# Rescheduling of the FFN weight loads and transposes, and a one-step shift of the attention score stage

A Trainium2 kernel in raw Bass, reviewed for correctness before it was run.

## The reference

~~~python
import numpy as np
import jax
import jax.numpy as jnp
def _softmax(x, axis=-1):
    return jax.nn.softmax(x, axis=axis)
def _gelu(x):
    return jax.nn.gelu(x, approximate=True)
def _silu(x):
    return jax.nn.silu(x)
def _sigmoid(x):
    return jax.nn.sigmoid(x)
def _layernorm(x, axis=-1, eps=1e-05):
    m = jnp.mean(x, axis=axis, keepdims=True)
    v = jnp.var(x, axis=axis, keepdims=True)
    return (x - m) / jnp.sqrt(v + eps)
def _scatter_add(tgt, idx, src, axis=0):
    return tgt.at[idx].add(src)
def _segment_sum(src, seg, n):
    return jax.ops.segment_sum(src, seg, n)
kernel_name = 'mk_perceiver_d1_seqx_r8_eab2a7'
def setup_inputs(seed: int=0):
    np.random.seed(seed)
    _w = jnp.asarray
    def _rec_inputs():
        import jax
        import jax.numpy as jnp
        _rk = jax.random.key(seed)
        x = -7.109e-05 + 0.9999 * jax.random.normal(jax.random.fold_in(_rk, 1), (1, 128, 512), jnp.float32)
        _lenS = 128 - jax.random.randint(jax.random.fold_in(_rk, 7), (1,), 0, max(1, 128 // 4) + 1, jnp.int32)
        _lenS2 = 2048 - jax.random.randint(jax.random.fold_in(_rk, 8), (1,), 0, max(1, 2048 // 4) + 1, jnp.int32)
        _ctx_4096P = jax.random.normal(jax.random.fold_in(_rk, 11), (1, 16, 512), jnp.float32)
        _ctx_4096c = jax.random.dirichlet(jax.random.fold_in(_rk, 511), 0.3 * jnp.ones((16,), jnp.float32), (1, 2048))
        _ctx_4096t = jnp.einsum('bsk,bkd->bsd', _ctx_4096c, _ctx_4096P)
        _ctx_4096t = _ctx_4096t * jax.lax.rsqrt(jnp.mean(jnp.square(_ctx_4096t)) + 1e-12) * 0.953939
        ctx_4096 = -0.00010331 + 0.999899 * (_ctx_4096t + 0.3 * jax.random.normal(jax.random.fold_in(_rk, 611), (1, 2048, 512), jnp.float32))
        return (x, ctx_4096)
    x, ctx_4096 = _rec_inputs()
    def _L0_xattn_setup():
        import jax, jax.numpy as jnp
        import numpy as np
        key = jax.random.key(seed)
        k1, k2 = jax.random.split(key)
        B, Lq, Lk, D = (16, 128, 256, 512)
        query = jax.random.normal(k1, (B, Lq, D), dtype=jnp.float32)
        key_t = jax.random.normal(k2, (B, Lk, D), dtype=jnp.float32)
        return {'query': query, 'key': key_t}
    _L0_xattn_all = _L0_xattn_setup()
    _L0_xattn_in = {k: v for k, v in _L0_xattn_all.items() if k in ()}
    del _L0_xattn_all
    def _L0_attn_setup():
        import jax, jax.numpy as jnp
        import numpy as np
        B, S, EMB = (2, 256, 512)
        NHEADS, KVHEADS, HEAD_D = (32, 8, 128)
        SPLITS = (NHEADS * HEAD_D, KVHEADS * HEAD_D, KVHEADS * HEAD_D)
        key = jax.random.key(seed)
        k1, k2, k3 = jax.random.split(key, 3)
        q = jax.random.normal(k1, (B, S, EMB), dtype=jnp.float32)
        w_qkv = jax.random.normal(k2, (sum(SPLITS), EMB), dtype=jnp.float32) * 0.02
        w_dense = jax.random.normal(k3, (EMB, NHEADS * HEAD_D), dtype=jnp.float32) * 0.02
        return {'q': q, 'w_qkv': w_qkv, 'w_dense': w_dense}
    _L0_attn_all = _L0_attn_setup()
    _L0_attn_in = {k: v for k, v in _L0_attn_all.items() if k in ('w_qkv', 'w_dense')}
    del _L0_attn_all
    def _L0_ffn_setup():
        import jax, jax.numpy as jnp
        import numpy as np
        HD, M = (512, 1792)
        key = jax.random.key(seed)
        k_x, k_g, k_u, k_d = jax.random.split(key, 4)
        scale = 1.0 / np.sqrt(HD)
        x = jax.random.normal(k_x, (4, 256, HD), dtype=jnp.float16)
        W_gate = jax.random.normal(k_g, (M, HD), dtype=jnp.float16) * jnp.float16(scale)
        W_up = jax.random.normal(k_u, (M, HD), dtype=jnp.float16) * jnp.float16(scale)
        W_down = jax.random.normal(k_d, (HD, M), dtype=jnp.float16) * jnp.float16(1.0 / np.sqrt(M))
        return {'x': x, 'W_gate': W_gate, 'W_up': W_up, 'W_down': W_down}
    _L0_ffn_all = _L0_ffn_setup()
    _L0_ffn_in = {k: v for k, v in _L0_ffn_all.items() if k in ('W_gate', 'W_up', 'W_down')}
    del _L0_ffn_all
    return {'x': x, 'ctx_4096': ctx_4096, 'L0_attn_w_qkv': _L0_attn_in['w_qkv'], 'L0_attn_w_dense': _L0_attn_in['w_dense'], 'L0_ffn_W_gate': _L0_ffn_in['W_gate'], 'L0_ffn_W_up': _L0_ffn_in['W_up'], 'L0_ffn_W_down': _L0_ffn_in['W_down']}
def reference(x, ctx_4096, L0_attn_w_qkv, L0_attn_w_dense, L0_ffn_W_gate, L0_ffn_W_up, L0_ffn_W_down):
    import jax
    import jax.numpy as jnp
    def _L0_xattn_ref(query, key):
        import jax, jax.numpy as jnp
        import numpy as np
        a = jnp.einsum('bqd,bkd->bqk', query, key)
        e = jax.nn.softmax(a, axis=-1)
        c = jnp.einsum('bqk,bkd->bqd', e, key)
        return c
    def _L0_attn_ref(q, w_qkv, w_dense):
        import jax, jax.numpy as jnp
        import numpy as np
        B, S, EMB = (2, 256, 512)
        NHEADS, KVHEADS, HEAD_D = (32, 8, 128)
        SPLITS = (NHEADS * HEAD_D, KVHEADS * HEAD_D, KVHEADS * HEAD_D)
        Bq, Sq, _ = q.shape
        qkv = q @ w_qkv.T
        qs, ks, vs = jnp.split(qkv, np.cumsum(SPLITS)[:-1], axis=-1)
        G = NHEADS // KVHEADS
        qh = qs.reshape(Bq, Sq, KVHEADS, G, HEAD_D)
        kh = ks.reshape(Bq, Sq, KVHEADS, HEAD_D)
        vh = vs.reshape(Bq, Sq, KVHEADS, HEAD_D)
        scale = 1.0 / jnp.sqrt(jnp.float32(HEAD_D))
        scores = jnp.einsum('bskgd,btkd->bkgst', qh, kh) * scale
        causal = jnp.tril(jnp.ones((Sq, Sq), dtype=bool))
        scores = jnp.where(causal, scores, jnp.finfo(scores.dtype).min)
        probs = jax.nn.softmax(scores, axis=-1)
        attn = jnp.einsum('bkgst,btkd->bskgd', probs, vh)
        attn = attn.reshape(Bq, Sq, NHEADS * HEAD_D)
        return attn @ w_dense.T
    def _L0_ffn_ref(x, W_gate, W_up, W_down):
        import jax, jax.numpy as jnp
        import numpy as np
        HD, M = (512, 1792)
        gate = jnp.einsum('bsh,mh->bsm', x, W_gate)
        up = jnp.einsum('bsh,mh->bsm', x, W_up)
        h = jax.nn.silu(gate) * up
        out = jnp.einsum('bsm,hm->bsh', h, W_down)
        return out
    x = x + _L0_xattn_ref(_layernorm(x, axis=-1), ctx_4096)
    x = x + _L0_attn_ref(_layernorm(x, axis=-1), L0_attn_w_qkv, L0_attn_w_dense)
    x = x + _L0_ffn_ref(_layernorm(x, axis=-1), L0_ffn_W_gate, L0_ffn_W_up, L0_ffn_W_down)
    return x
_drawn_inputs = setup_inputs
def setup_inputs(seed=0):
    import zlib
    import numpy as np
    out = dict(_drawn_inputs(seed))
    spreads = {}
    factors = {}
    for name, (base, spread) in spreads.items():
        noise = np.random.default_rng([zlib.crc32(name.encode()), seed]).standard_normal(out[name].shape)
        drawn = base * np.exp(spread * noise) if base else spread * noise
        out[name] = jnp.asarray(drawn.astype(out[name].dtype))
    for name, factor in factors.items():
        out[name] = (out[name] * factor).astype(out[name].dtype)
    return out
~~~

## The kernel before

This version passed the check below.

~~~python
from contextlib import ExitStack
import concourse.bass as bass
from concourse import mybir
ALU = mybir.AluOpType
ACT = mybir.ActivationFunctionType
AX_X = mybir.AxisListType.X
F32 = mybir.dt.float32
F32R = mybir.dt.float32r
F16 = mybir.dt.float16
BF16 = mybir.dt.bfloat16
U32 = mybir.dt.uint32
P = 128
TB = 4
RAW_SLOTS = 6
EARLY_SLOTS = 3
AHEAD = 4
WT_SLOTS = 14
TP_BANKS = 3
ATT_SLOTS = 4
LEAD = 3
EPS = 1e-5
MASKED = -1e30
def plan_blocks(n_ctx, n_kv, n_q):
    blocks = [("ctx", i) for i in range(n_ctx)]
    blocks += [("k", i) for i in range(n_kv)] + [("v", i) for i in range(n_kv)]
    blocks += [("q", g) for g in range(AHEAD)]
    for g in range(AHEAD, n_q):
        blocks += [("dense", g - AHEAD), ("q", g)]
    return blocks + [("dense", g) for g in range(n_q - AHEAD, n_q)]
def perceiver_layer_kernel(nc: bass.Bass, x, ctx_in, w_qkv, w_dense, w_gate, w_up, w_down, out):
    _, S, D = x.shape
    SK = ctx_in.shape[1]
    HD = w_dense.shape[1]
    M = w_gate.shape[0]
    DH = 128
    KVD = (w_qkv.shape[0] - HD) // 2
    KVH = KVD // DH
    G = HD // KVD
    BW = TB * P
    assert S == P and D == BW and G == TB and SK % BW == 0 and M % (4 * 64) == 0
    SCALE = float(DH) ** -0.5
    NCTX, NKV, NQ = SK // BW, KVD // BW, HD // BW
    BLOCKS = plan_blocks(NCTX, NKV, NQ)
    NB = len(BLOCKS)
    EARLY_BLOCKS = RAW_SLOTS + EARLY_SLOTS
    NU = NB * TB
    last_unit = {k: b * TB + TB - 1 for b, k in enumerate(BLOCKS)}
    PC_IN = D // 4 // 64
    PC_DN = M // 4 // 64
    JG, JD = M // 32, D // 32
    NF = -(-PC_DN // 2)
    with ExitStack() as ctx:
        def sb(name, shape, dt=F32):
            return ctx.enter_context(nc.sbuf_tensor(name, shape, dt))
        def sem(name):
            return ctx.enter_context(nc.semaphore(name))
        raw = sb("raw", [P, RAW_SLOTS, TB, BW])
        wt_hi = sb("wt_hi", [P, WT_SLOTS, BW], F32R)
        wt_lo = sb("wt_lo", [P, WT_SLOTS, BW], F32R)
        ffn_wt = sb("ffn_wt", [P, 3, M * 2])
        x_sb = sb("x_sb", [P, D])
        x1_sb = sb("x1_sb", [P, D])
        xn_sb = sb("xn_sb", [P, D])
        xT_hi = sb("xT_hi", [P, TB, P], F32R)
        xT_lo = sb("xT_lo", [P, TB, P], F32R)
        kT_hi = sb("kT_hi", [P, KVH, P], F32R)
        kT_lo = sb("kT_lo", [P, KVH, P], F32R)
        v_hi = sb("v_hi", [P, KVH, P], F32R)
        v_lo = sb("v_lo", [P, KVH, P], F32R)
        qk_sb = sb("qk_sb", [P, BW])
        qT_hi = sb("qT_hi", [P, G * P], F32R)
        qT_lo = sb("qT_lo", [P, G * P], F32R)
        p_sb = sb("p_sb", [P, G, P])
        pn_sb = sb("pn_sb", [P, G, P])
        pT_hi = sb("pT_hi", [P, G * P], F32R)
        pT_lo = sb("pT_lo", [P, G * P], F32R)
        aT_hi = sb("aT_hi", [P, ATT_SLOTS, G, P], F32R)
        aT_lo = sb("aT_lo", [P, ATT_SLOTS, G, P], F32R)
        ident = sb("ident", [P, P])
        ident_b = sb("ident_b", [P, P], BF16)
        mask = sb("mask", [P, G, P], BF16)
        stats = sb("stats", [P, 3, 6])
        mv = sb("mv", [P, 3, 2])
        rstd = sb("rstd", [P, 3])
        var_eps = sb("var_eps", [P, 3])
        minus_half = sb("minus_half", [P, 1])
        x_max = sb("x_max", [P, NCTX])
        x_negmax = sb("x_negmax", [P, 2])
        x_sum = sb("x_sum", [P, NCTX])
        x_tot = sb("x_tot", [P, 2])
        s_max = sb("s_max", [P, NQ, G])
        s_negmax = sb("s_negmax", [P, NQ, G])
        s_sum = sb("s_sum", [P, NQ, G])
        s_inv = sb("s_inv", [P, NQ, G])
        flat = ffn_wt[:].rearrange("p a b -> p (a b)")
        xp_sb = flat[:, 0:SK].rearrange("p (b n) -> p b n", b=NCTX)
        xpT_sb = flat[:, SK:2 * SK].rearrange("p (b n) -> p b n", b=NCTX)
        early = flat[:, 2 * SK:2 * SK + EARLY_SLOTS * TB * BW].rearrange("p (s t n) -> p s t n", s=EARLY_SLOTS, t=TB)
        def raw_slot(b):
            if b < EARLY_BLOCKS:
                return b, (raw[:, b] if b < RAW_SLOTS else early[:, b - RAW_SLOTS]), None
            s = (b - EARLY_BLOCKS) % RAW_SLOTS
            return s, raw[:, s], (b - EARLY_BLOCKS if b < EARLY_BLOCKS + RAW_SLOTS else b - RAW_SLOTS)
        def raw_count(b):
            before = raw_slot(b)[2]
            return (0 if b == 0 else 16) if before is None else 16 + raw_count(before)
        GROW = M * 2
        area = raw[:].rearrange("p s t n -> p (s t n)")
        down_at = ((NB - 6 - EARLY_BLOCKS) % RAW_SLOTS) * TB * BW
        down_raw = area[:, down_at:down_at + GROW]
        taken = [0]
        def carve(n, dt=F32):
            words = n if dt == F32 else n // 2
            if taken[0] == down_at:
                taken[0] += GROW
            assert taken[0] + words <= down_at or taken[0] >= down_at + GROW
            v = area[:, taken[0]:taken[0] + words]
            taken[0] += words
            return v if dt == F32 else v.bitcast(dt)
        x2_sb = carve(D)
        x3T_hi = carve(TB * P, F16).rearrange("p (c t) -> p c t", c=TB)
        x3T_lo = carve(TB * P, F16).rearrange("p (c t) -> p c t", c=TB)
        silu_sb = [carve(BW) for _ in range(NF)]
        h_sb = [carve(BW) for _ in range(NF)]
        hT_rest = silu_sb
        hT_hi = [carve(BW, BF16) for _ in range(NF)]
        hT_mid = [carve(BW, BF16) for _ in range(NF)]
        hT_lo = [carve(BW, BF16) for _ in range(NF)]
        out_sb = carve(D)
        bank = [ctx.enter_context(nc.psum_tensor(f"bank{i}", [P, BW], F32)) for i in range(8)]
        tp = bank[0:TP_BANKS]
        x_scores = bank[3:3 + NCTX]
        x_out = bank[7]
        scores, xpose, att_out, dense = bank[4:8]
        def proj_bank(n):
            return dense if n % 2 and n < 2 * NKV + AHEAD else bank[3]
        raw_landed = [sem(f"raw_landed{i}") for i in range(EARLY_BLOCKS)]
        ctx0_landed = [sem(f"ctx0_landed{c}") for c in range(TB)]
        x_landed = sem("x_landed")
        ffn_landed = [sem(f"ffn_landed{i}") for i in range(3)]
        out_stored = sem("out_stored")
        consts_ready = sem("consts_ready")
        unit_transposed = sem("unit_transposed")
        hi_ready = sem("hi_ready")
        lo_ready = sem("lo_ready")
        unit_used = sem("unit_used")
        var_ready = sem("var_ready")
        rstd_ready = sem("rstd_ready")
        norm_ready = sem("norm_ready")
        xpose_ready = sem("xpose_ready")
        xpose_hi_ready = sem("xpose_hi_ready")
        xpose_lo_ready = sem("xpose_lo_ready")
        x_negmax_ready = sem("x_negmax_ready")
        x_exp_ready = sem("x_exp_ready")
        x_pT_ready = sem("x_pT_ready")
        x_pT_copied = sem("x_pT_copied")
        x_pv_done = sem("x_pv_done")
        qk_copied = sem("qk_copied")
        v_hi_ready = sem("v_hi_ready")
        v_lo_ready = sem("v_lo_ready")
        scored = sem("scored")
        negmax_ready = sem("negmax_ready")
        exp_ready = sem("exp_ready")
        inv_ready = sem("inv_ready")
        probs_ready = sem("probs_ready")
        pT_ready = sem("pT_ready")
        pT_hi_ready = sem("pT_hi_ready")
        pT_lo_ready = sem("pT_lo_ready")
        att_ready = sem("att_ready")
        aT_hi_ready = sem("aT_hi_ready")
        aT_lo_ready = sem("aT_lo_ready")
        dve_done = sem("dve_done")
        ffn_wt_ready = [sem(f"ffn_wt_ready{i}") for i in range(3)]
        gate_ready = sem("gate_ready")
        up_ready = sem("up_ready")
        silu_ready = sem("silu_ready")
        h_ready = sem("h_ready")
        hT_ready = sem("hT_ready")
        hT_hi_ready = sem("hT_hi_ready")
        rest_ready = sem("rest_ready")
        hT_mid_ready = sem("hT_mid_ready")
        hT_lo_ready = sem("hT_lo_ready")
        down_done = sem("down_done")
        result_ready = sem("result_ready")
        def block_src(kind, i):
            if kind == "dense":
                return w_dense[:, i * BW:(i + 1) * BW].rearrange("(t p) n -> p t n", p=P)
            rows = {"ctx": ctx_in[0], "q": w_qkv[0:HD], "k": w_qkv[HD:HD + KVD], "v": w_qkv[HD + KVD:]}[kind]
            return rows[i * BW:(i + 1) * BW].rearrange("(t p) n -> p t n", p=P)
        ffn_raw = [ffn_wt[:, 1, :], ffn_wt[:, 2, :], down_raw]
        ffn_dram = [w_gate, w_up, w_down]
        ffn_pc = [PC_IN, PC_IN, PC_DN]
        ffn_j = [JG, JG, JD]
        ffn_step_j = [512 // (32 * pc) for pc in ffn_pc]
        ffn_ops = [j // s for j, s in zip(ffn_j, ffn_step_j)]
        def ffn_view(w, part):
            return ffn_wt[:, w, :].bitcast(F16).rearrange("p (c n h) -> p c n h", c=ffn_pc[w], h=2)[part]
        PROJ = [k for k in BLOCKS if k[0] in "kvq"]
        QK = [k for k in PROJ if k[0] != "v"]
        COPY, XPOSE, SCORE, INVERSE, PROBS, VALUES = range(6)
        when = {}
        for k in PROJ:
            when[k, COPY], when[k, XPOSE] = last_unit[k] + 1, last_unit[k] + 2
            if k[0] == "q":
                before = ("q", k[1] - 1)
                if k[1] > 0:
                    when[k, XPOSE] = max(when[k, XPOSE], when[before, SCORE] + 1)
                    when[k, COPY] = max(when[k, COPY], when[before, XPOSE] + 1)
                when[k, SCORE] = when[k, XPOSE] + 2
                if k[1] > 0:
                    when[k, SCORE] = max(when[k, SCORE], when[before, PROBS] + 1)
                when[k, INVERSE] = when[k, SCORE] + 2
                when[k, PROBS] = when[k, SCORE] + 5
                when[k, VALUES] = when[k, PROBS] + 2
        X_AHEAD = NCTX * TB + LEAD + 2
        KV_AHEAD = (NCTX + NKV) * TB
        PV_AHEAD = KV_AHEAD + TP_BANKS
        STEPS = range(NCTX * TB, NU)
        N_LN = 2
        def due(step, stage):
            return [k for k in PROJ if when.get((k, stage)) == step]
        ffn_at = {}
        for n in range(ffn_ops[0]):
            ffn_at[TB * 12 + 3 * n] = (0, n)
        for n in range(ffn_ops[1]):
            ffn_at[TB * 17 + 3 * n] = (1, n)
        GATE_AT, UP_AT = 14, 17
        groups = [min(2, PC_DN - 2 * f) for f in range(NF)]
        gate_bank = [bank[i] for i in (0, 2, 4, 0)]
        up_bank = [bank[i] for i in (1, 3, 6, 1)]
        hT_bank = [bank[i] for i in (5, 2, 5, 2)]
        block = ctx.enter_context(nc.Block())
        @block.sync
        def _(sp):
            sp.dma_start(x_sb[:], x[0]).then_inc(x_landed, 16)
            def load_ffn(w):
                pc = ffn_pc[w]
                dst = ffn_raw[w].bitcast(F16).rearrange("p (j d) -> p j d", j=ffn_j[w])
                for i in range(4):
                    src = ffn_dram[w][:, i * pc * 64:(i + 1) * pc * 64].rearrange("(j b) d -> b j d", b=32)
                    sp.dma_start(dst[32 * i:32 * i + 32], src).then_inc(ffn_landed[w], 16)
            for b, (kind, i) in enumerate(BLOCKS):
                slot, dst, old = raw_slot(b)
                if old is not None and BLOCKS[old][0] == "ctx":
                    sp.wait_ge(x_pv_done, old + 1)
                elif old is not None:
                    sp.wait_ge(unit_transposed, TB * (old + 1))
                if b == GATE_AT:
                    sp.wait_ge(x_pv_done, NCTX)
                    sp.wait_ge(unit_transposed, TB * EARLY_BLOCKS)
                    load_ffn(0)
                if b == UP_AT:
                    load_ffn(1)
                if b == NB - 2:
                    sp.wait_ge(unit_transposed, TB * (NB - 4))
                    load_ffn(2)
                src = block_src(kind, i)
                if b == 0:
                    for c in range(TB):
                        s = slice(c * P, (c + 1) * P)
                        sp.dma_start(dst[:, :, s], src[:, :, s]).then_inc(ctx0_landed[c], 16)
                else:
                    sp.dma_start(dst, src).then_inc(raw_landed[slot], 16)
            sp.wait_ge(result_ready, 1)
            sp.dma_start(out[0], out_sb).then_inc(out_stored, 16)
            sp.wait_ge(out_stored, 16)
        CONSTS = 7
        @block.gpsimd
        def _(pool):
            def inverse_root(k):
                pool.wait_ge(var_ready, k + 1)
                nc.gpsimd.tensor_tensor(rstd[:, k:k + 1], var_eps[:, k:k + 1], minus_half[:],
                                        ALU.pow).then_inc(rstd_ready, 1)
            nc.gpsimd.memset(minus_half[:], -0.5).then_inc(consts_ready, 1)
            nc.gpsimd.memset(ident[:], 0.0).then_inc(consts_ready, 1)
            nc.gpsimd.memset(ident_b[:], 0.0).then_inc(consts_ready, 1)
            nc.gpsimd.memset(mask[:], 0.0).then_inc(consts_ready, 1)
            pool.wait_ge(consts_ready, 4)
            for m in (ident, ident_b):
                nc.gpsimd.affine_select(out=m[:], in_=m[:], compare_op=ALU.not_equal, fill=1.0, base=0,
                                        pattern=[[-1, P]], channel_multiplier=1).then_inc(consts_ready, 1)
            nc.gpsimd.affine_select(out=mask[:], in_=mask[:], compare_op=ALU.is_ge, fill=MASKED, base=0,
                                    pattern=[[0, G], [-1, P]], channel_multiplier=1).then_inc(consts_ready, 1)
            inverse_root(0)
            inverse_root(1)
            for g in range(NQ):
                pool.wait_ge(inv_ready, g + 1)
                if g >= 1:
                    pool.wait_ge(pT_ready, g)
                nc.gpsimd.tensor_tensor(pn_sb[:], p_sb[:], s_inv[:, g, :].unsqueeze(2).to_broadcast([P, G, P]),
                                        ALU.mult).then_inc(probs_ready, 1)
            inverse_root(2)
        @block.tensor
        def _(pe):
            done = [0]
            def transposes_to(n):
                for u in range(done[0], min(n, NU)):
                    b, c = divmod(u, TB)
                    slot, src, _ = raw_slot(b)
                    if b == 0:
                        pe.wait_ge(ctx0_landed[c], 16)
                    elif c == 0:
                        pe.wait_ge(raw_landed[slot], raw_count(b))
                    if u >= TP_BANKS:
                        pe.wait_ge(lo_ready, u - TP_BANKS + 1)
                    for t in range(TB):
                        last = nc.tensor.transpose(tp[u % TP_BANKS][:, t * P:(t + 1) * P],
                                                   src[:, t, c * P:(c + 1) * P], ident[:])
                    last.then_inc(unit_transposed, 1)
                done[0] = max(done[0], min(n, NU))
            def transpose4(dst, tile_of, signal):
                for t in range(TB):
                    last = nc.tensor.transpose(dst[:, t * P:(t + 1) * P], tile_of(t), ident[:])
                last.then_inc(signal, 1)
            def left(n):
                kind, i = PROJ[n]
                if kind == "v":
                    pe.wait_ge(v_lo_ready, i + 1)
                else:
                    pe.wait_ge(qk_copied, QK.index(PROJ[n]) + 1)
            def product(u):
                b, c = divmod(u, TB)
                kind, i = BLOCKS[b]
                first, final = c == 0, c == TB - 1
                if kind == "dense":
                    hi, lo, dst = aT_hi[:, i % ATT_SLOTS, c, :], aT_lo[:, i % ATT_SLOTS, c, :], dense
                    first, final = first and i == 0, final and i == NQ - 1
                    if c == 0:
                        pe.wait_ge(aT_lo_ready, i + 1)
                    if first:
                        left(2 * NKV + AHEAD - 1)
                elif kind == "ctx":
                    hi, lo, dst = xT_hi[:, c, :], xT_lo[:, c, :], x_scores[i]
                    if u == 0:
                        pe.wait_ge(xpose_lo_ready, 1)
                else:
                    n = PROJ.index((kind, i))
                    hi, lo, dst = xT_hi[:, c, :], xT_lo[:, c, :], proj_bank(n)
                    if c == 0 and n == 0:
                        pe.wait_ge(xpose_lo_ready, 2)
                    elif c == 0 and n >= 2:
                        left(n - 1 if proj_bank(n) is proj_bank(n - 1) else n - 2)
                pe.wait_ge(lo_ready, u + 1)
                w_hi, w_lo = wt_hi[:, u % WT_SLOTS, :], wt_lo[:, u % WT_SLOTS, :]
                nc.tensor.matmul(dst[:], hi, w_hi, start=first, stop=False)
                nc.tensor.matmul(dst[:], hi, w_lo, start=False, stop=False)
                nc.tensor.matmul(dst[:], lo, w_hi, start=False, stop=final).then_inc(unit_used, 1)
            pe.wait_ge(consts_ready, CONSTS)
            transposes_to(1)
            pe.wait_ge(norm_ready, 1)
            transpose4(bank[7], lambda t: xn_sb[:, t * P:(t + 1) * P], xpose_ready)
            for u in range(NCTX * TB):
                transposes_to(u + LEAD + 1)
                product(u)
            transposes_to(X_AHEAD)
            for b in range(NCTX):
                pe.wait_ge(x_exp_ready, b + 1)
                transpose4(x_scores[b], lambda t: xp_sb[:, b, t * P:(t + 1) * P], x_pT_ready)
            for b in range(NCTX):
                pe.wait_ge(x_pT_copied, b + 1)
                for t in range(TB):
                    mm = nc.tensor.matmul(x_out[:], xpT_sb[:, b, t * P:(t + 1) * P], raw[:, b, t, :],
                                          start=(b == 0 and t == 0), stop=(b == NCTX - 1 and t == TB - 1))
                mm.then_inc(x_pv_done, 1)
                if b == 0:
                    transposes_to(KV_AHEAD)
            transposes_to(PV_AHEAD)
            pe.wait_ge(norm_ready, 2)
            transpose4(xpose, lambda t: xn_sb[:, t * P:(t + 1) * P], xpose_ready)
            def transpose_qk(j):
                pe.wait_ge(qk_copied, j + 1)
                pe.wait_ge(xpose_lo_ready, N_LN + j)
                transpose4(xpose, lambda t: qk_sb[:, t * P:(t + 1) * P], xpose_ready)
            def score(g):
                pe.wait_ge(xpose_lo_ready, N_LN + NKV + g + 1)
                if g >= 1:
                    pe.wait_ge(pT_lo_ready, g)
                nc.tensor.matmul(scores[:], ident_b[:], mask[:].rearrange("p g t -> p (g t)"),
                                 start=True, stop=False)
                for h in range(G):
                    s = slice(h * P, (h + 1) * P)
                    nc.tensor.matmul(scores[:, s], qT_hi[:, s], kT_hi[:, g, :], start=False, stop=False)
                    nc.tensor.matmul(scores[:, s], qT_hi[:, s], kT_lo[:, g, :], start=False, stop=False)
                    mm = nc.tensor.matmul(scores[:, s], qT_lo[:, s], kT_hi[:, g, :], start=False,
                                          stop=(h == G - 1))
                mm.then_inc(scored, 1)
            def transpose_probs(g):
                pe.wait_ge(probs_ready, g + 1)
                transpose4(scores, lambda t: pn_sb[:, t, :], pT_ready)
            def values(g):
                pe.wait_ge(pT_lo_ready, g + 1)
                if g == 0:
                    pe.wait_ge(v_lo_ready, NKV)
                else:
                    pe.wait_ge(aT_lo_ready, g)
                nc.tensor.matmul(att_out[:], v_hi[:, g, :], pT_hi[:], start=True, stop=False)
                nc.tensor.matmul(att_out[:], v_hi[:, g, :], pT_lo[:], start=False, stop=False)
                nc.tensor.matmul(att_out[:], v_lo[:, g, :], pT_hi[:], start=False, stop=True).then_inc(att_ready, 1)
            for step in STEPS:
                transposes_to(step + LEAD + 1)
                for kind, i in due(step, XPOSE):
                    if kind != "v":
                        transpose_qk(QK.index((kind, i)))
                for kind, i in due(step, SCORE):
                    if kind == "q":
                        score(i)
                for kind, i in due(step, PROBS):
                    if kind == "q":
                        transpose_probs(i)
                for kind, i in due(step, VALUES):
                    if kind == "q":
                        values(i)
                product(step)
            pe.wait_ge(norm_ready, 3)
            transpose4(xpose, lambda t: xn_sb[:, t * P:(t + 1) * P], xpose_ready)
            def gate_up(f):
                n = 64 * groups[f]
                if f == 0:
                    pe.wait_ge(xpose_lo_ready, N_LN + len(QK) + 1)
                    for w in range(2):
                        pe.wait_ge(ffn_wt_ready[w], ffn_ops[w])
                if f == NF - 1:
                    pe.wait_ge(h_ready, 1)
                for w, dst, signal in ((0, gate_bank[f], gate_ready), (1, up_bank[f], up_ready)):
                    view = ffn_wt[:, w, :].bitcast(F16).rearrange("p (c i m h) -> p c i m h", c=PC_IN, i=4, h=2)
                    for c in range(TB):
                        mv_w = view[:, c // 2, :, 128 * f:128 * f + n, c % 2]
                        o = dst[:, 0:4 * n].rearrange("p (i m) -> p i m", i=4)
                        nc.tensor.matmul(o, x3T_hi[:, c, :], mv_w, start=(c == 0), stop=False)
                        mm = nc.tensor.matmul(o, x3T_lo[:, c, :], mv_w, start=False, stop=(c == TB - 1))
                    mm.then_inc(signal, 1)
            def transpose_h(f):
                pe.wait_ge(h_ready, f + 1)
                if f >= 2:
                    pe.wait_ge(rest_ready, f - 1)
                for t in range(2 * groups[f]):
                    last = nc.tensor.transpose(hT_bank[f][:, t * P:(t + 1) * P], h_sb[f][:, t * P:(t + 1) * P], ident[:])
                last.then_inc(hT_ready, 1)
            def down(f):
                if f == 0:
                    pe.wait_ge(ffn_wt_ready[2], ffn_ops[2])
                pe.wait_ge(hT_lo_ready, f + 1)
                view = ffn_wt[:, 2, :].bitcast(F16).rearrange("p (c n h) -> p c h n", c=PC_DN, h=2)
                for t in range(2 * groups[f]):
                    w = view[:, 2 * f + t // 2, t % 2, :]
                    for k, part in enumerate((hT_hi, hT_mid, hT_lo)):
                        mm = nc.tensor.matmul(x_out[:], part[f][:, t * P:(t + 1) * P], w,
                                              start=(f == 0 and t == 0 and k == 0),
                                              stop=(f == NF - 1 and t == 2 * groups[f] - 1 and k == 2))
                if f == NF - 1:
                    mm.then_inc(down_done, 1)
            for f in range(NF + 2):
                if f < NF:
                    gate_up(f)
                if 1 <= f <= NF:
                    transpose_h(f - 1)
                if f >= 2:
                    down(f - 2)
        @block.scalar
        def _(act):
            done = [0]
            def highs_to(n):
                for u in range(done[0], min(n, NU)):
                    act.wait_ge(unit_transposed, u + 1)
                    if u >= WT_SLOTS:
                        act.wait_ge(unit_used, u - WT_SLOTS + 1)
                    nc.scalar.activation(wt_hi[:, u % WT_SLOTS, :], tp[u % TP_BANKS][:], ACT.Copy).then_inc(hi_ready, 1)
                done[0] = max(done[0], min(n, NU))
            highs_to(1)
            act.wait_ge(xpose_ready, 1)
            nc.scalar.activation(xT_hi[:].rearrange("p c t -> p (c t)"), bank[7][:], ACT.Copy).then_inc(xpose_hi_ready, 1)
            for u in range(NCTX * TB):
                highs_to(u + LEAD + 1)
            highs_to(X_AHEAD)
            act.wait_ge(x_negmax_ready, 1)
            for b in range(NCTX):
                nc.scalar.activation(xp_sb[:, b, :], x_scores[b][:], ACT.Exp, bias=x_negmax[:, 0:1],
                                     accum_out=x_sum[:, b:b + 1]).then_inc(x_exp_ready, 1)
            highs_to(PV_AHEAD)
            act.wait_ge(xpose_ready, 2)
            nc.scalar.activation(xT_hi[:].rearrange("p c t -> p (c t)"), xpose[:], ACT.Copy).then_inc(xpose_hi_ready, 1)
            for step in STEPS:
                highs_to(step + LEAD + 1)
                for kind, i in due(step, COPY):
                    act.wait_ge(unit_used, last_unit[kind, i] + 1)
                    src = proj_bank(PROJ.index((kind, i)))
                    if kind == "v":
                        nc.scalar.activation(v_hi[:, TB * i:TB * i + TB, :].rearrange("p h e -> p (h e)"), src[:],
                                             ACT.Copy).then_inc(v_hi_ready, 1)
                    else:
                        j = QK.index((kind, i))
                        act.wait_ge(xpose_ready, N_LN + j)
                        nc.scalar.activation(qk_sb[:], src[:], ACT.Copy).then_inc(qk_copied, 1)
                for kind, i in due(step, XPOSE):
                    if kind == "v":
                        continue
                    act.wait_ge(xpose_ready, N_LN + QK.index((kind, i)) + 1)
                    if kind == "k":
                        hi = kT_hi[:, TB * i:TB * i + TB, :].rearrange("p h t -> p (h t)")
                    else:
                        hi = qT_hi[:]
                        if i >= 1:
                            act.wait_ge(scored, i)
                    nc.scalar.activation(hi, xpose[:], ACT.Copy).then_inc(xpose_hi_ready, 1)
                for kind, i in due(step, SCORE):
                    if kind != "q":
                        continue
                    act.wait_ge(negmax_ready, i + 1)
                    if i >= 1:
                        act.wait_ge(probs_ready, i)
                    for h in range(G):
                        nc.scalar.activation(p_sb[:, h, :], scores[:, h * P:(h + 1) * P], ACT.Exp,
                                             bias=s_negmax[:, i, h:h + 1], scale=SCALE,
                                             accum_out=s_sum[:, i, h:h + 1]).then_inc(exp_ready, 1)
                for kind, i in due(step, PROBS):
                    if kind != "q":
                        continue
                    act.wait_ge(pT_ready, i + 1)
                    if i >= 1:
                        act.wait_ge(att_ready, i)
                    nc.scalar.activation(pT_hi[:], scores[:], ACT.Copy).then_inc(pT_hi_ready, 1)
                for kind, i in due(step, VALUES):
                    if kind != "q":
                        continue
                    act.wait_ge(att_ready, i + 1)
                    if i >= ATT_SLOTS:
                        act.wait_ge(unit_used, last_unit["dense", i - ATT_SLOTS] + 1)
                    nc.scalar.activation(aT_hi[:, i % ATT_SLOTS].rearrange("p h t -> p (h t)"), att_out[:],
                                         ACT.Copy).then_inc(aT_hi_ready, 1)
            act.wait_ge(xpose_ready, N_LN + len(QK) + 1)
            act.wait_ge(unit_transposed, NU)
            nc.scalar.activation(x3T_hi.rearrange("p c t -> p (c t)"), xpose[:], ACT.Copy).then_inc(xpose_hi_ready, 1)
            for f in range(NF + 1):
                if f < NF:
                    n = 256 * groups[f]
                    act.wait_ge(gate_ready, f + 1)
                    nc.scalar.activation(silu_sb[f][:, 0:n], gate_bank[f][:, 0:n], ACT.Silu).then_inc(silu_ready, 1)
                if f >= 1:
                    n = 256 * groups[f - 1]
                    act.wait_ge(hT_ready, f)
                    nc.scalar.activation(hT_hi[f - 1][:, 0:n], hT_bank[f - 1][:, 0:n], ACT.Copy).then_inc(hT_hi_ready, 1)
                    act.wait_ge(rest_ready, f)
                    nc.scalar.activation(hT_mid[f - 1][:, 0:n], hT_rest[f - 1][:, 0:n], ACT.Copy)\
                        .then_inc(hT_mid_ready, 1)
        @block.vector
        def _(dve):
            chain = [0]
            def link(ins):
                chain[0] += 1
                ins.then_inc(dve_done, 1)
                dve.wait_ge(dve_done, chain[0])
            done = [0]
            def lows_to(n):
                for u in range(done[0], min(n, NU)):
                    dve.wait_ge(hi_ready, u + 1)
                    nc.vector.tensor_tensor(wt_lo[:, u % WT_SLOTS, :], tp[u % TP_BANKS][:],
                                            wt_hi[:, u % WT_SLOTS, :].bitcast(F32), ALU.subtract).then_inc(lo_ready, 1)
                done[0] = max(done[0], min(n, NU))
            def paired(v, c):
                return v.rearrange("p (i c a h) -> p c h i a", i=4, c=c, h=2)
            def chunked(v, c):
                return v.rearrange("p (c h i a) -> p c h i a", c=c, h=2, i=4)
            def norm(k, src):
                link(nc.vector.bn_stats(stats[:, k, :], src))
                link(nc.vector.bn_aggr(mv[:, k, :], stats[:, k, :]))
                nc.vector.tensor_scalar(var_eps[:, k:k + 1], mv[:, k, 1:2], EPS, None, ALU.add).then_inc(var_ready, 1)
                dve.wait_ge(rstd_ready, k + 1)
                parts = [(xn_sb[:], src)]
                if k == 2:
                    parts = [(chunked(xn_sb[:], PC_IN)[:, c], paired(src, PC_IN)[:, c]) for c in range(PC_IN)]
                for dst, part in parts:
                    last = nc.vector.tensor_scalar(dst, part, mv[:, k, 0:1], rstd[:, k:k + 1], ALU.subtract, ALU.mult)
                last.then_inc(norm_ready, 1)
            def ffn_transpose(w, n):
                if n == 0:
                    dve.wait_ge(ffn_landed[w], 64)
                    if w >= 1:
                        dve.wait_ge(ffn_wt_ready[w - 1], ffn_ops[w - 1])
                j0, j1 = n * ffn_step_j[w], (n + 1) * ffn_step_j[w]
                pc = ffn_pc[w]
                src = ffn_raw[w].bitcast(U32)[:, j0 * pc * 32:j1 * pc * 32]
                dst = ffn_wt[:, w, :].bitcast(U32).rearrange("p (c j b) -> p j c b", c=pc, b=32)[:, j0:j1]
                nc.vector.transpose(dst, src.rearrange("p (j c a) -> p j c a", c=pc, a=32)).then_inc(ffn_wt_ready[w], 1)
            dve.wait_ge(x_landed, 16)
            norm(0, x_sb[:])
            lows_to(1)
            dve.wait_ge(xpose_hi_ready, 1)
            nc.vector.tensor_tensor(xT_lo[:].rearrange("p c t -> p (c t)"), bank[7][:],
                                    xT_hi[:].rearrange("p c t -> p (c t)").bitcast(F32),
                                    ALU.subtract).then_inc(xpose_lo_ready, 1)
            for u in range(NCTX * TB):
                lows_to(u + LEAD + 1)
                if u % TB == TB - 1:
                    b = u // TB
                    dve.wait_ge(unit_used, u + 1)
                    nc.vector.tensor_reduce(x_max[:, b:b + 1], x_scores[b][:], AX_X, ALU.max).then_inc(dve_done, 1)
                    chain[0] += 1
            dve.wait_ge(dve_done, chain[0])
            link(nc.vector.tensor_reduce(x_negmax[:, 1:2], x_max[:], AX_X, ALU.max))
            nc.vector.tensor_scalar(x_negmax[:, 0:1], x_negmax[:, 1:2], -1.0, None, ALU.mult).then_inc(x_negmax_ready, 1)
            lows_to(X_AHEAD)
            for b in range(NCTX):
                dve.wait_ge(x_pT_ready, b + 1)
                nc.vector.tensor_copy(xpT_sb[:, b, :], x_scores[b][:]).then_inc(x_pT_copied, 1)
            link(nc.vector.tensor_reduce(x_tot[:, 0:1], x_sum[:], AX_X, ALU.add))
            link(nc.vector.reciprocal(x_tot[:, 1:2], x_tot[:, 0:1]))
            lows_to(KV_AHEAD)
            dve.wait_ge(x_pv_done, NCTX)
            link(nc.vector.scalar_tensor_tensor(out=x1_sb[:], in0=x_out[:], scalar=x_tot[:, 1:2], in1=x_sb[:],
                                                op0=ALU.mult, op1=ALU.add))
            norm(1, x1_sb[:])
            lows_to(PV_AHEAD)
            dve.wait_ge(xpose_hi_ready, 2)
            nc.vector.tensor_tensor(xT_lo[:].rearrange("p c t -> p (c t)"), xpose[:],
                                    xT_hi[:].rearrange("p c t -> p (c t)").bitcast(F32),
                                    ALU.subtract).then_inc(xpose_lo_ready, 1)
            for step in STEPS:
                lows_to(step + LEAD + 1)
                for kind, i in due(step, COPY):
                    if kind == "v":
                        dve.wait_ge(v_hi_ready, i + 1)
                        s = slice(TB * i, TB * i + TB)
                        nc.vector.tensor_tensor(v_lo[:, s, :].rearrange("p h e -> p (h e)"),
                                                proj_bank(PROJ.index((kind, i)))[:],
                                                v_hi[:, s, :].rearrange("p h e -> p (h e)").bitcast(F32),
                                                ALU.subtract).then_inc(v_lo_ready, 1)
                for kind, i in due(step, XPOSE):
                    if kind == "v":
                        continue
                    dve.wait_ge(xpose_hi_ready, N_LN + QK.index((kind, i)) + 1)
                    if kind == "k":
                        s = slice(TB * i, TB * i + TB)
                        lo, hi = (v[:, s, :].rearrange("p h t -> p (h t)") for v in (kT_lo, kT_hi))
                    else:
                        lo, hi = qT_lo[:], qT_hi[:]
                    nc.vector.tensor_tensor(lo, xpose[:], hi.bitcast(F32), ALU.subtract).then_inc(xpose_lo_ready, 1)
                for kind, i in due(step, SCORE):
                    if kind != "q":
                        continue
                    dve.wait_ge(scored, i + 1)
                    link(nc.vector.tensor_reduce(s_max[:, i, :], scores[:].rearrange("p (g t) -> p g t", g=G),
                                                 AX_X, ALU.max))
                    nc.vector.tensor_scalar(s_negmax[:, i, :], s_max[:, i, :], -SCALE, None,
                                            ALU.mult).then_inc(negmax_ready, 1)
                if step in ffn_at:
                    ffn_transpose(*ffn_at[step])
                for kind, i in due(step, INVERSE):
                    if kind != "q":
                        continue
                    dve.wait_ge(exp_ready, G * (i + 1))
                    nc.vector.reciprocal(s_inv[:, i, :], s_sum[:, i, :]).then_inc(inv_ready, 1)
                for kind, i in due(step, PROBS):
                    if kind != "q":
                        continue
                    dve.wait_ge(pT_hi_ready, i + 1)
                    nc.vector.tensor_tensor(pT_lo[:], scores[:], pT_hi[:].bitcast(F32), ALU.subtract)\
                        .then_inc(pT_lo_ready, 1)
                for kind, i in due(step, VALUES):
                    if kind != "q":
                        continue
                    dve.wait_ge(aT_hi_ready, i + 1)
                    nc.vector.tensor_tensor(aT_lo[:, i % ATT_SLOTS].rearrange("p h t -> p (h t)"), att_out[:],
                                            aT_hi[:, i % ATT_SLOTS].rearrange("p h t -> p (h t)").bitcast(F32),
                                            ALU.subtract).then_inc(aT_lo_ready, 1)
            for n in range(ffn_ops[2]):
                ffn_transpose(2, n)
            dve.wait_ge(unit_used, NU)
            link(nc.vector.tensor_tensor(x2_sb, dense[:], x1_sb[:], ALU.add))
            norm(2, x2_sb)
            dve.wait_ge(xpose_hi_ready, N_LN + len(QK) + 1)
            nc.vector.tensor_tensor(x3T_lo.rearrange("p c t -> p (c t)"), xpose[:],
                                    x3T_hi.rearrange("p c t -> p (c t)"), ALU.subtract).then_inc(xpose_lo_ready, 1)
            for f in range(NF + 1):
                if f < NF:
                    n = 256 * groups[f]
                    dve.wait_ge(silu_ready, f + 1)
                    dve.wait_ge(up_ready, f + 1)
                    c = groups[f]
                    for k in range(c):
                        last = nc.vector.tensor_tensor(chunked(h_sb[f][:, 0:n], c)[:, k],
                                                       paired(up_bank[f][:, 0:n], c)[:, k],
                                                       paired(silu_sb[f][:, 0:n], c)[:, k], ALU.mult)
                    last.then_inc(h_ready, 1)
                if f >= 1:
                    n = 256 * groups[f - 1]
                    dve.wait_ge(hT_hi_ready, f)
                    nc.vector.tensor_tensor(hT_rest[f - 1][:, 0:n], hT_bank[f - 1][:, 0:n], hT_hi[f - 1][:, 0:n],
                                            ALU.subtract).then_inc(rest_ready, 1)
                    dve.wait_ge(hT_mid_ready, f)
                    nc.vector.tensor_tensor(hT_lo[f - 1][:, 0:n], hT_rest[f - 1][:, 0:n], hT_mid[f - 1][:, 0:n],
                                            ALU.subtract).then_inc(hT_lo_ready, 1)
            dve.wait_ge(down_done, 1)
            nc.vector.tensor_tensor(out_sb, x_out[:], x2_sb, ALU.add).then_inc(result_ready, 1)
_INS = ["x", "ctx_4096", "L0_attn_w_qkv", "L0_attn_w_dense", "L0_ffn_W_gate", "L0_ffn_W_up", "L0_ffn_W_down"]
def kernel(**inputs):
    import numpy as np
    import concourse.bacc as bacc
    from concourse.bass_utils import run_bass_kernel_spmd
    nc = bacc.Bacc("TRN2", target_bir_lowering=False, num_devices=1)
    arrays, args = {}, []
    for name in _INS:
        a = np.ascontiguousarray(inputs[name])
        arrays[f"in_{name}"] = a
        args.append(nc.dram_tensor(f"in_{name}", a.shape, mybir.dt.from_np(a.dtype), kind="ExternalInput").ap())
    out = nc.dram_tensor("out", inputs["x"].shape, F32, kind="ExternalOutput").ap()
    perceiver_layer_kernel(nc, *args, out)
    r = run_bass_kernel_spmd(nc, [arrays], core_ids=[0])
    return r.results[0]["out"]
~~~

## The change

The change smooths the tail of the fused layer. Gate and up weight loads are split into quarters and slipped between the block loads from block 15 on, and the down weights load after the last block, so that FFN traffic no longer holds up the attention weights. The vector engine does the gate and up transposes late in the step loop, and the down transposes after the third normalised input is ready, where they overlap the gate and up matmuls. Each query's score stage moves one step later to leave more slack after its transpose.

~~~diff
--- before.py
+++ after.py
@@ -205,9 +205,9 @@
                 before = ("q", k[1] - 1)
                 if k[1] > 0:
                     when[k, XPOSE] = max(when[k, XPOSE], when[before, SCORE] + 1)
                     when[k, COPY] = max(when[k, COPY], when[before, XPOSE] + 1)
-                when[k, SCORE] = when[k, XPOSE] + 2
+                when[k, SCORE] = when[k, XPOSE] + 3
                 if k[1] > 0:
                     when[k, SCORE] = max(when[k, SCORE], when[before, PROBS] + 1)
                 when[k, INVERSE] = when[k, SCORE] + 2
                 when[k, PROBS] = when[k, SCORE] + 5
@@ -218,50 +218,42 @@
         STEPS = range(NCTX * TB, NU)
         N_LN = 2
         def due(step, stage):
             return [k for k in PROJ if when.get((k, stage)) == step]
-        ffn_at = {}
-        for n in range(ffn_ops[0]):
-            ffn_at[TB * 12 + 3 * n] = (0, n)
-        for n in range(ffn_ops[1]):
-            ffn_at[TB * 17 + 3 * n] = (1, n)
-        GATE_AT, UP_AT = 14, 17
+        ffn_at = {TB * (NB - 5) + n: (0, n) for n in range(ffn_ops[0])}
+        ffn_at |= {TB * (NB - 3) + n: (1, n) for n in range(ffn_ops[1])}
+        FFN_AT = EARLY_BLOCKS + RAW_SLOTS
         groups = [min(2, PC_DN - 2 * f) for f in range(NF)]
         gate_bank = [bank[i] for i in (0, 2, 4, 0)]
         up_bank = [bank[i] for i in (1, 3, 6, 1)]
         hT_bank = [bank[i] for i in (5, 2, 5, 2)]
         block = ctx.enter_context(nc.Block())
         @block.sync
         def _(sp):
             sp.dma_start(x_sb[:], x[0]).then_inc(x_landed, 16)
-            def load_ffn(w):
+            def load_ffn(w, i):
                 pc = ffn_pc[w]
                 dst = ffn_raw[w].bitcast(F16).rearrange("p (j d) -> p j d", j=ffn_j[w])
-                for i in range(4):
-                    src = ffn_dram[w][:, i * pc * 64:(i + 1) * pc * 64].rearrange("(j b) d -> b j d", b=32)
-                    sp.dma_start(dst[32 * i:32 * i + 32], src).then_inc(ffn_landed[w], 16)
+                src = ffn_dram[w][:, i * pc * 64:(i + 1) * pc * 64].rearrange("(j b) d -> b j d", b=32)
+                sp.dma_start(dst[32 * i:32 * i + 32], src).then_inc(ffn_landed[w], 16)
             for b, (kind, i) in enumerate(BLOCKS):
                 slot, dst, old = raw_slot(b)
                 if old is not None and BLOCKS[old][0] == "ctx":
                     sp.wait_ge(x_pv_done, old + 1)
                 elif old is not None:
                     sp.wait_ge(unit_transposed, TB * (old + 1))
-                if b == GATE_AT:
-                    sp.wait_ge(x_pv_done, NCTX)
-                    sp.wait_ge(unit_transposed, TB * EARLY_BLOCKS)
-                    load_ffn(0)
-                if b == UP_AT:
-                    load_ffn(1)
-                if b == NB - 2:
-                    sp.wait_ge(unit_transposed, TB * (NB - 4))
-                    load_ffn(2)
+                if 0 <= b - FFN_AT < 8:
+                    load_ffn(*divmod(b - FFN_AT, 4))
                 src = block_src(kind, i)
                 if b == 0:
                     for c in range(TB):
                         s = slice(c * P, (c + 1) * P)
                         sp.dma_start(dst[:, :, s], src[:, :, s]).then_inc(ctx0_landed[c], 16)
                 else:
                     sp.dma_start(dst, src).then_inc(raw_landed[slot], 16)
+            sp.wait_ge(unit_transposed, TB * (NB - 4))
+            for i in range(4):
+                load_ffn(2, i)
             sp.wait_ge(result_ready, 1)
             sp.dma_start(out[0], out_sb).then_inc(out_stored, 16)
             sp.wait_ge(out_stored, 16)
         CONSTS = 7
@@ -661,16 +653,16 @@
                     dve.wait_ge(aT_hi_ready, i + 1)
                     nc.vector.tensor_tensor(aT_lo[:, i % ATT_SLOTS].rearrange("p h t -> p (h t)"), att_out[:],
                                             aT_hi[:, i % ATT_SLOTS].rearrange("p h t -> p (h t)").bitcast(F32),
                                             ALU.subtract).then_inc(aT_lo_ready, 1)
-            for n in range(ffn_ops[2]):
-                ffn_transpose(2, n)
             dve.wait_ge(unit_used, NU)
             link(nc.vector.tensor_tensor(x2_sb, dense[:], x1_sb[:], ALU.add))
             norm(2, x2_sb)
             dve.wait_ge(xpose_hi_ready, N_LN + len(QK) + 1)
             nc.vector.tensor_tensor(x3T_lo.rearrange("p c t -> p (c t)"), xpose[:],
                                     x3T_hi.rearrange("p c t -> p (c t)"), ALU.subtract).then_inc(xpose_lo_ready, 1)
+            for n in range(ffn_ops[2]):
+                ffn_transpose(2, n)
             for f in range(NF + 1):
                 if f < NF:
                     n = 256 * groups[f]
                     dve.wait_ge(silu_ready, f + 1)
~~~

## The check

The check is the build for the chip, then a run in the instruction-level simulator with its race detector on. The run must end, and the outputs must be finite and agree with the reference within bounds. The ways it can end:

A. it passes
B. a data race: two accesses to the same memory (SBUF, PSUM or DRAM) that nothing orders, a PSUM bank conflict among them
C. a semaphore race: a wait that different increments can meet, or an increment or clear that is not ordered with a wait and can change what the wait sees
D. deadlock or hang: instructions wait on each other for ever, whether the build finds the cycle, the simulator stops, or the run times out
E. NaN or inf turns up in an output or on the way
F. wrong values: finite, but they differ from the reference by more than the check allows
G. a read of memory that was never written or still holds another tile's data, or an access out of bounds
H. the build refuses the kernel: no space, an operand or instruction that the hardware rules do not allow, or a check of the builder such as low-precision accumulation
I. the chip stops the program with an error

## The review, before the run

Constants: NCTX=4, NKV=2, NQ=8, NB=24, NU=96, `EARLY_BLOCKS`=9, `FFN_AT`=15, `ffn_ops`=[7, 7, 8].

**Removed SP waits (least trusted place).** The old code waited for `x_pv_done` 4 and `unit_transposed` 36 before the gate load. Gate raw is flat[3584:7168], over the tail of `xpT_sb` and early slots 0 and 1. Up raw is flat[7168:10752], over early slots 1 and 2.
- At b=12, `old`=3 is a ctx block, so SP has already run `sp.wait_ge(x_pv_done, old + 1)` with value 4.
- At b=15, `raw_slot` gives `old`=9, so SP waits for `unit_transposed` 40. Early blocks 6 to 8 end at unit 35.
- Both waits precede `load_ffn(*divmod(b - FFN_AT, 4))` in SP order. The dropped waits are implied.

**Quarter loads.** b=15..18 gives (0,0..3) and b=19..22 gives (1,0..3). Each quarter adds 16, so `ffn_landed[w]` still ends at the 64 that DVE waits for. No partial value is used.

**Down load.** `down_at`=6144, so `down_raw` is [6144:9728], in slots 3 and 4. Their last blocks are 18 and 19, and the wait of TB*20=80 covers both. Blocks 22 and 23 now load earlier, under their own waits of 68 and 72. The carved tiles skip the range: `hT_hi` ends at 6144 and `hT_mid` starts at 9728.

**FFN transposes on DVE.** Gate runs at steps 76..82 and up at 84..90. The keys do not clash and all lie below 96.
- Step 76 follows `lows_to(80)`, so block 19 has landed, and SP issued all gate quarters before it.
- Step 84 follows `lows_to(88)`. The last up quarter needs only `unit_transposed` 68. Neither wait can form a cycle.
- Overwrites of the raw areas stay guarded by `dve.wait_ge(ffn_wt_ready[w - 1], ffn_ops[w - 1])`.

**Down transposes after `x3T_lo`.** PE may now read `ffn_wt[:, 0]` and `ffn_wt[:, 1]` while DVE writes `ffn_wt[:, 2]`; these are disjoint. PE `down(0)` waits for `ffn_wt_ready[2]` 8. The first h product follows on DVE, and nothing the transposes need depends on it. Writing `x2_sb` needs only `unit_used` 96, which is still awaited.

**Shifted score schedule.**

| q | XPOSE | SCORE | PROBS | VALUES | dense starts |
|---|---|---|---|---|---|
| 0 | 37 | 40 | 45 | 47 | 48 |
| 1 | 41 | 46 | 51 | 53 | 56 |
| 2 | 47 | 52 | 57 | 59 | 64 |
| 3 | 53 | 58 | 63 | 65 | 72 |
| 4 | 59 | 64 | 69 | 71 | 80 |
| 5 | 65 | 70 | 75 | 77 | 84 |
| 6 | 73 | 76 | 81 | 83 | 88 |
| 7 | 81 | 84 | 89 | 91 | 92 |

- The tight cases are q0 (47 before 48) and q7 (91 before 92). `values` is issued a step before the product that waits for `aT_lo_ready`, and ACT and DVE split the result in that earlier step.
- At step 48, PE also waits through `left(7)` for q3's copy. ACT does it at step 48, needing `unit_used` 48 and `xpose_ready` 7. PE supplies both by step 47, and unit 51 is transposed before `product(48)`.
- XPOSE(i) follows SCORE(i-1), so ACT's `scored` wait is met. SCORE(i) follows PROBS(i-1), so `pT_lo_ready` is met. PROBS(i) follows VALUES(i-1), so `att_ready` is met.
- `aT` slot reuse: VALUES of q4..q7 at 71, 77, 83 and 91 follow the last units of dense 0..3, which are 51, 59, 67 and 75.

**PSUM.** Bank reuse is still ordered by semaphores. Bank 7 passes from `dense` to `x_out` after the x2 read, through `norm_ready` 3. Gate and up banks 0 to 4 and 6 follow `xpose_lo_ready`, signalled after every main-loop DVE read.

**Shapes and numerics.** Slices, dtypes and arithmetic are unchanged; only the order moved.

Chances: A 93%, B 2%, C 1%, D 2%, E 0.3%, F 0.7%, G 0.4%, H 0.4%, I 0.2%.

Forecast: A

## The result

The version passed the check.

## Which parts matter

Each of these was run through the same check:

- the change without its part at lines 264 to 264 (from `sp.wait_ge(result_ready, 1)`) of the kernel before: deadlocked ("DeadlockException: Deadlock detected! / simulate(): machine quiescent with 50 timeline(s) still parked — deadlock: /   core 0 I-104: parked on SemWait { wait: SyncWait { sync_type: semaphore, id: 162, ant_name: Some("result_ready"), wait_mode: sem_ge_imm, wait_value: Some(1), wait_reg: None }, receive_overhead_ns: 0 }")

## Why

The version passed: the run ended, the race detector stayed quiet and the outputs agreed with the reference. The reasons below are read from the code. One run with a part left out bears on one of them.

**Gate and up loads without their old waits.** `FFN_AT = EARLY_BLOCKS + RAW_SLOTS` is 15.
- Gate raw lies at flat[3584:7168], over the last `xpT_sb` block and early slots 0 and 1. Up raw lies at flat[7168:10752], over early slots 1 and 2.
- Block 12 has `old` = 3, a ctx block, so `sp.wait_ge(x_pv_done, old + 1)` has already demanded 4.
- Block 15 has `old` = 9, so `sp.wait_ge(unit_transposed, TB * (old + 1))` demands 40. The early blocks 6 to 8 end at unit 35.
- SP issues in order, so both hold before the first quarter is loaded.

The margin is one block. At block 14, `old` is 5 and the wait is only 24, so a quarter issued there would be unordered with transposes still reading the early slots (not run).

**Quarter counts.** Blocks 15 to 18 issue gate quarters 0 to 3, and blocks 19 to 22 the up quarters. Each adds 16, and `dve.wait_ge(ffn_landed[w], 64)` asks for the full sum. A range of seven instead of eight would leave the up semaphore at 48 and DVE waiting for ever (not run).

**Down load.** `down_raw` covers [6144:9728], in raw slots 3 and 4, last used by blocks 18 and 19. `sp.wait_ge(unit_transposed, TB * (NB - 4))` is 80, exactly the end of block 19. A wait of 76 would leave block 19's transposes unordered with the load (not run).

The left-out run concerns this part. On SP, the wait for `result_ready` follows the block loop. On DVE, `ffn_transpose(2, n)` follows `x3T_lo`, and the final add that raises `result_ready` comes later still. The change has also removed the old load inside the loop, so without the new lines nothing raises `ffn_landed[2]`. DVE then stands at its wait for 64, never reaches the final add, and SP waits for DVE. The tool message names SP's wait on `result_ready`; DVE's wait is read from the code.

**Down transposes moved.** They write `ffn_wt[:, 2]`, while PE's gate and up products read `ffn_wt[:, 0]` and `ffn_wt[:, 1]`. Up's raw bytes in `ffn_wt[:, 2]` are protected by `dve.wait_ge(ffn_wt_ready[w - 1], ffn_ops[w - 1])`. The reader, `down(0)`, waits for `ffn_wt_ready[2]` at 8.

**Gate and up transposes.** The keys run over steps 76 to 82 and 84 to 90, all below 96 and without a clash. Their loads need at most `unit_transposed` 68, which PE reaches in step 64, so no cycle closes.

**Later score stage.** Query 0 now runs its stages XPOSE, SCORE, PROBS and VALUES at steps 37, 40, 45 and 47, and dense 0 starts at 48. Query 7 reaches VALUES at 91 and dense 7 starts at 92. With a further step, VALUES would share a step with the dense product, where PE issues `values` first, but q3's copy, which `product(48)` awaits through `left(7)`, would move to step 49, behind ACT's wait for unit 52, which PE transposes only after `product(48)` (not run). With two further steps, `product(48)` would wait for `aT_lo_ready` ahead of the `values(0)` that feeds it, and PE would block itself (not run).

**Not settled.** No run leaves out the score shift, the quarter loads or the moved transposes singly. No timing is shown, so whether the tail became shorter is open.

## On a chip

The pass says nothing of speed on a chip, and no timing is shown. The quarters share one semaphore per weight while in flight; the Trainium skill's page "DMA: Bandwidth & Descriptors" says partial counts do not tell which bytes have landed, and the code waits only for the full 64. No chip run is shown.

## The review in hindsight

The review forecast A and was right. The deciding step was to look for each removed SP wait elsewhere in SP's own order: "At b=12, `old`=3 is a ctx block" and "At b=15, `raw_slot` gives `old`=9, so SP waits for `unit_transposed` 40." That turned an apparent loss of protection into two stronger or equal waits already passed.

The recomputed stage table closed the other open question. It showed `values` still ahead of the dense product that needs it for all eight queries, with one step to spare for queries 0 and 7.

The left-out run shows that the moved down load is needed; the review checked that load's slots and its wait, but did not count its increments on `ffn_landed[2]`. No real flaw shows. It could have added how narrow the first margin is: at block 14 the inherited wait is only 24.

## What to carry to other kernels

When a change deletes explicit waits, find the wait in the same engine's earlier program that implies each one, and put numbers on both. When a load is split and moved, recount every increment against the full value awaited, since an intermediate DMA count does not say which bytes have landed. When a load moves from one place to another, check that it is still issued exactly once: here, leaving out its new place alone deadlocked the kernel.
